# A change to a kernel

A Trainium2 kernel in raw Bass. Each change is traced through the code before it is run; then its result is given, and at the end why.

## The inputs

From the reference program:

~~~python
kernel_name = 'mk_vit_tower_cls_d1_tok_img768_r4_4b7ce9'
~~~

The reference program's inputs, by name, type and shape:

~~~text
x: float32 [64, 3, 224, 224]
cls_tok: float32 [1, 1, 192]
L0_tok_W_lin: float32 [192, 768]
L0_tok_b_lin: float32 [192]
L0_tok_cls_token: float32 [1, 192]
L0_attn_w_qkv: float32 [576, 192]
L0_attn_w_proj: float32 [192, 192]
L0_attn_b_proj: float32 [192]
L0_ffn_w_in: float32 [1024, 192]
L0_ffn_g_in: float32 [192]
L0_ffn_w_out: float32 [192, 512]
L0_ffn_g_out: float32 [512]
~~~

## The kernel

This version passes the check below. Parts that the changes do not touch are left out, as marked.

~~~python
from contextlib import ExitStack
import numpy as np
import concourse.bass as bass
from concourse import mybir
ALU = mybir.AluOpType
ACT = mybir.ActivationFunctionType
F32 = mybir.dt.float32
F32R = mybir.dt.float32r
BF16 = mybir.dt.bfloat16
AX = mybir.AxisListType
IMGS = 64
GRID = 14
PATCHES = GRID * GRID
TOKENS = PATCHES + 2
TT = TOKENS // 2
TILE = 128
TILES = IMGS * TOKENS // TILE
KDIM = 768
KC = KDIM // 128
D = 192
DC = D // 2
REST = D - 128
HEADS = 12
DH = D // HEADS
GROUPS = 3
PAIRS = HEADS // 2
QK = 2 * D
FF = 512
FC = FF // 128
# ... lines 30 to 32 left out
MAGIC = 12582912.0
BANK = 512
KEEP = 4
LATE = 1
# ... lines 37 to 40 left out
TBUF = 4
# ... lines 42 to 44 left out
VSLOT = 3
VRING = 6
VHEAD = 2 * DH
VROW = HEADS * VHEAD
DENS = HEADS * TOKENS // 22
QRING = 4 * TOKENS
ORING = 8 * TILE
def first_image(i):
    return TILE * i // TOKENS
def final_image(i):
    return (TILE * i + TILE - 1) // TOKENS
def final_tile(b):
    return (TOKENS * b + TOKENS - 1) // TILE
def half_steps():
# ... lines 59 to 78 stand in the diff
    return [when.index(s)] if s in when else []
def token_runs(i):
    runs, p = [], 0
    while p < TILE:
        half, at = divmod((TILE * i + p) % TOKENS, TT)
        n = min(TILE - p, TT - at)
# ... lines 85 to 87 left out
def qk_count(i):
    return sum(32 * len(pieces(TILE * n, TILE, QRING)) for n in range(i % 2, i + 1, 2))
def beyond(i):
    return max(0, TILE * i % XPLACES + TILE - XPLACES)
def pieces(at, size, ring):
    at %= ring
    n = min(size, ring - at)
# ... lines 95 to 101 stand in the diff
    return sum(len(token_runs(n)) for n in range(i % ring, i + 1, ring))
def tab_count(i):
    return 16 * (i // TABS + 1) + (16 * (3 * len(token_runs(0)) - 1) if i % TABS == 0 else 0)
def build(nc, ins, out):
    (x_d, wlin_d, bias_d, wqkv_d, wproj_d, bproj_d, win_d, wout_d, gin_d, gout_d,
     cos_d, sin_d, ident_d, onehot_d) = ins
    out_rows = out.rearrange("a n d -> (a n) d")
    tab_d = nc.dram_tensor("joined", (2 * TOKENS, TAB), F32, kind="Internal").ap()
    rden_d = nc.dram_tensor("rden_kept", (2, 4, GROUPS * TOKENS), F32, kind="Internal").ap()
    with ExitStack() as ctx:
        def sb(name, shape, dt=F32):
            return ctx.enter_context(nc.sbuf_tensor(name, shape, dt))
        def pb(name, shape, dt=F32):
            return ctx.enter_context(nc.psum_tensor(name, shape, dt))
# ... lines 116 to 124 stand in the diff
        ident = sb("ident", [128, 128])
        identb = sb("identb", [128, 128], BF16)
        ones = sb("ones", [128, 128])
        mhalf = sb("mhalf", [128, 1])
        wabs = sb("wabs", [128, 2])
        wmean = sb("wmean", [128, 2])
        wscale = sb("wscale", [128, 2])
        wstep = sb("wstep", [128, 2])
        xp = sb("xp", [128, KC, XPLACES + TILE])
# ... lines 134 to 147 stand in the diff
        vaug = sb("vaug", [TT, VRING, 2, VROW])
        prob = sb("prob", [TT, 2, HEADS, TOKENS])
        osb = sb("osb", [128, 2, GROUPS, TOKENS])
# ... lines 151 to 155 left out
        st1 = sb("st1", [128, TBUF, 6])
        mv1 = sb("mv1", [128, TBUF, 2])
# ... lines 158 to 160 left out
        st2 = sb("st2", [128, TBUF, 6])
        mv2 = sb("mv2", [128, TBUF, 2])
        ve2 = sb("ve2", [128, TBUF])
        rstd2 = sb("rstd2", [128, TBUF])
        u = sb("u", [128, TBUF, D])
# ... lines 166 to 168 left out
        sx = sb("sx", [128, TBUF])
# ... lines 170 to 181 stand in the diff
        ss = sb("ss", [128, TBUF])
# ... lines 183 to 194 left out
        yiT = sb("yiT", [128, 2, FC, TILE], BF16)
        score = pb("score", [128, 4, BANK])
        turn = pb("turn", [128, 4, BANK])
        turnb = turn[:, :, :].bitcast(BF16)
# ... lines 199 to 203 left out
        weights_ready = sem("weights_ready")
        wsum_ready = sem("wsum_ready")
# ... lines 206 to 214 left out
        h_ready = sem("h_ready")
        stats1 = sem("stats1")
        norm1 = sem("norm1")
# ... lines 218 to 224 stand in the diff
        qkT_cleared = sem("qkT_cleared")
# ... lines 226 to 232 stand in the diff
        nmaxT_copied = sem("nmaxT_copied")
# ... lines 234 to 240 stand in the diff
        o_copied = sem("o_copied")
# ... lines 242 to 249 left out
        h2_ready = sem("h2_ready")
        stats2 = sem("stats2")
# ... lines 252 to 260 left out
        xiT_copied = sem("xiT_copied")
        ffin_ready = sem("ffin_ready")
        tanh_ready = sem("tanh_ready")
        ag_ready = sem("ag_ready")
        y_ready = sem("y_ready")
# ... lines 266 to 272 left out
        yiT_copied = sem("yiT_copied")
# ... lines 274 to 282 stand in the diff
        def _(sp):
            def load(b):
                if b >= XSLOT:
                    sp.wait_ge(embedded, final_tile(b - XSLOT) + 1)
# ... lines 287 to 313 left out
            def place_v(i):
                sp.wait_ge(v_copied, i + 1)
                over = (TILE * (i + 1) - 1) // TOKENS - VRING
# ... lines 317 to 322 left out
            def place_qk(i):
# ... lines 324 to 326 left out
                over = (TILE * (i + 1) - 1 - QRING) // TOKENS
# ... lines 328 to 333 left out
            def place_o(b):
# ... lines 335 to 347 left out
            def place_rec(b):
# ... lines 349 to 356 left out
            def place_max(b):
                sp.wait_ge(nmaxT_copied, b + 1)
                place = TOKENS * b % QRING
# ... lines 360 to 362 left out
            def store(i):
                sp.wait_ge(out_ready, i + 1)
                if i >= TBUF:
                    sp.wait_ge(stored[i % TBUF], 16 * (i // TBUF))
                sp.dma_start(out_rows[TILE * i:TILE * (i + 1), :], h[:, i % HRING, :]).then_inc(stored[i % TBUF], 16)
# ... lines 368 to 374 left out
                load_tab(i)
# ... lines 376 to 418 stand in the diff
                if score_freed[0] is not None:
                    pe.wait_ge(*score_freed[0])
                score_freed[0] = (freed, count)
# ... lines 422 to 433 stand in the diff
                if i == 0:
# ... lines 435 to 437 left out
                for b in range(first_image(i), final_image(i) + 1):
                    if i > 0:
# ... lines 440 to 446 stand in the diff
                        pe.wait_ge(loaded_embed, 16)
                        pe.wait_ge(x_loaded[0], 16)
                    last = pe.matmul(turn[:, k, 0:D], xp[:, c, place:place + TILE], wlin[:, c, :],
                                     start=(c == 0), stop=(c == KC - 1))
                last.then_inc(embedded, 1)
            def transpose_xn(i):
# ... lines 453 to 480 stand in the diff
                    for r in range(4):
                        rows = slice(32 * r, 32 * r + 31)
                        last = pe.matmul(score[0:TT, r, t * TOKENS:(t + 1) * TOKENS],
                                         qkTr[rows, g, place + t * TT:place + (t + 1) * TT],
                                         qkTr[rows, GROUPS + g, place:place + TOKENS], start=True, stop=True)
# ... lines 486 to 492 stand in the diff
            def exp_scores(n):
                b, g = divmod(n, GROUPS)
                pe.wait_ge(nmax_placed[b % 2], 16 * GROUPS * (b // 2 + 1))
                take_score(exp_done, n + 1)
                place = TOKENS * b % QRING
                for t in range(2):
                    for r in range(4):
                        rows = slice(32 * r, 32 * r + 32)
                        last = pe.matmul(score[0:TT, r, t * TOKENS:(t + 1) * TOKENS],
# ... lines 502 to 520 stand in the diff
                        last = pe.matmul(turn[32 * r:32 * r + 32, k, 0:TOKENS], vaug[:, b % VRING, t, VHEAD * hd:VHEAD * hd + VHEAD],
                                         prob[:, t, hd, :], start=(t == 0), stop=(t == 1), skip_group_check=True)
# ... lines 523 to 529 stand in the diff
                    .then_inc(proj_ready, 1)
            def transpose_xr(i):
# ... lines 532 to 555 stand in the diff
                last.then_inc(yiT_ready, 1)
            def ffn_out(i):
# ... lines 558 to 564 stand in the diff
                last.then_inc(ffout_ready, 1)
            pe.wait_ge(setup_pool, SETUP_POOL)
            pe.wait_ge(setup_dve, 1)
# ... lines 568 to 625 stand in the diff
                    act.wait_ge(qk_placed[i % 2], qk_count(i - 2))
                act.activation(qkd[:, i % 2, :, :], turn[:, bank_of["qkT", i], 0:QK].rearrange("p (g n) -> p g n", g=GROUPS),
                               ACT.Copy).then_inc(qkT_copied, 1)
            def copy_maxT(b):
                act.wait_ge(nmaxT_ready, b + 1)
                if b >= 2:
                    act.wait_ge(nmax_placed[b % 2], 16 * GROUPS * (b // 2))
                act.activation(nmaxT[:, b % 2, :], turn[0:HEADS, bank_of["nmaxT", b], 0:TOKENS], ACT.Copy).then_inc(nmaxT_copied, 1)
            def exps(n):
                b, g = divmod(n, GROUPS)
                act.wait_ge(st_ready, n + 1)
                if b >= 1:
                    act.wait_ge(pv_ready, n - GROUPS + 1)
                act.activation(prob[:, :, 4 * g:4 * g + 4, :].rearrange("p t r n -> p r t n"),
# ... lines 640 to 650 stand in the diff
                if b >= 2:
                    act.wait_ge(den_placed[b % 2], 16 * (b // 2))
                    act.wait_ge(num_placed[b % 2], 32 * (b // 2))
                act.activation(osb[:, b % 2, g, :], turn[:, bank_of["pv", n], 0:TOKENS], ACT.Copy).then_inc(o_copied, 1)
            def copy_xiT(i):
# ... lines 656 to 662 stand in the diff
                act.wait_ge(qx, 4 * i + 4)
                if i >= 2:
                    act.wait_ge(ag_ready, i - 1)
                act.activation(th[:, i % 2, :], turn[:, bank_of["ffin", i] + 1, :], ACT.Tanh, scale=fxh[:, i % TBUF:i % TBUF + 1])\
                    .then_inc(tanh_ready, 1)
            def sum_squares(i):
                act.wait_ge(y_ready, i + 1)
                if i >= 1:
                    act.wait_ge(ss_ready, i)
                act.activation(junk[:, :], y[:, i % 2, :], ACT.Square, accum_out=ss[:, i % TBUF:i % TBUF + 1])\
                    .then_inc(ss_ready, 1)
            def round_x(i):
                act.wait_ge(qx, 4 * i + 4)
                if i >= 1:
                    act.wait_ge(xi_ready, i)
                act.activation(xr[:, :], u[:, i % TBUF, :], ACT.Copy, scale=sx[:, i % TBUF:i % TBUF + 1],
                               bias=MAGIC).then_inc(xr_ready, 1)
            def even_x(i):
                act.wait_ge(xr_ready, i + 1)
                if i >= 2:
                    act.wait_ge(xiT_ready, i - 1)
                act.activation(xi[:, i % 2, :], xr[:, :], ACT.Copy, bias=-MAGIC).then_inc(xi_ready, 1)
            def even_y(i):
                act.wait_ge(yr_ready, i + 1)
                if i >= 2:
                    act.wait_ge(yiT_ready, i - 1)
                act.activation(yi[:, i % 2, :], yr[:, :], ACT.Copy, bias=-MAGIC).then_inc(yi_ready, 1)
            def round_y(i):
                act.wait_ge(qy, 4 * i + 4)
                if i >= 1:
                    act.wait_ge(yi_ready, i)
                act.activation(yr[:, :], yg[:, i % 2, :], ACT.Copy, scale=sy[:, i % TBUF:i % TBUF + 1],
                               bias=MAGIC).then_inc(yr_ready, 1)
            def copy_yiT(i):
                act.wait_ge(yiT_ready, i + 1)
                if i >= 2:
                    act.wait_ge(ffout_ready, i - 1)
                act.activation(yiT[:, i % 2, :, :], turnb[:, bank_of["yiT", i], 0:FF].rearrange("p (c n) -> p c n", c=FC),
                               ACT.Copy).then_inc(yiT_copied, 1)
            act.dma_start(wlin[:, 0:KC // 2, :], wlin_d[:, 0:KC // 2, :]).then_inc(begun_embed, 16)
            act.dma_start(wlin[:, KC // 2:KC, :], wlin_d[:, KC // 2:KC, :]).then_inc(loaded_embed, 16)
            for copy in range(2):
                rows = tab_d[copy * TOKENS:(copy + 1) * TOKENS, :].rearrange("(h a) c -> a h c", h=2)
# ... lines 706 to 716 stand in the diff
                    act.dma_start(t[TT:128, :], d[0:128 - TT, :]).then_inc(loaded_ffn, 16)
            act.wait_ge(setup_pool, SETUP_POOL)
# ... lines 719 to 767 stand in the diff
            def scale_weights():
                dve.wait_ge(wsum_ready, 2)
                dve.tensor_scalar(wmean[:, 0:1], turn[:, bank_of["win"], 0:1], 1.0 / (2 * FF * D), EPS_Q, ALU.mult,
                                  ALU.max).then_inc(weights_ready, 1)
                dve.tensor_scalar(wmean[:, 1:2], turn[:, bank_of["wout"], 0:1], 1.0 / (FF * D), EPS_Q, ALU.mult,
                                  ALU.max).then_inc(weights_ready, 1)
                dve.wait_ge(weights_ready, 2)
                dve.reciprocal(wscale[:, :], wmean[:, :]).then_inc(setup_dve, 1)
# ... lines 776 to 782 stand in the diff
                dve.tensor_scalar(win[:, :, :], win[:, :, :], MAGIC + 1.0, MAGIC - 1.0, ALU.min, ALU.max)\
                    .then_inc(setup_dve, 1)
                dve.wait_ge(setup_dve, 8)
                dve.tensor_scalar(winq[:, :, :], win[:, :, :], MAGIC, None, ALU.subtract).then_inc(weights_ready, 1)
            def round_wout():
                dve.tensor_scalar(wout[:, :, :], wout[:, :, :], wscale[:, 1:2], MAGIC, ALU.mult, ALU.add)\
# ... lines 789 to 794 left out
            def add_bias(i):
                dve.wait_ge(embedded, i + 1)
                dve.wait_ge(tab_loaded[i % TABS], tab_count(i))
                if i >= HRING:
                    dve.wait_ge(stored[i % TBUF], 16 * ((i - HRING) // TBUF + 1))
                dve.tensor_tensor(h[:, i % HRING, :], turn[:, bank_of["embed", i], 0:D], tab[:, i % TABS, 0:D], ALU.add).then_inc(h_ready, 1)
            def stats(i, entered, st, mv, done):
                dve.wait_ge(entered, i + 1)
                dve.bn_stats(st[:, i % TBUF, :], h[:, i % HRING, :]).then_inc(done, 1)
                dve.wait_ge(done, 2 * i + 1)
                dve.bn_aggr(mv[:, i % TBUF, :], st[:, i % TBUF, :]).then_inc(done, 1)
            def row_max(n):
# ... lines 807 to 813 left out
            def invert(b):
                dve.wait_ge(den_placed[b % 2], 16 * (b // 2 + 1))
                if b >= 2:
                    dve.wait_ge(rden_stored[b % 2], 16 * (b // 2))
                dve.reciprocal(rden[:, b % 2, :], den[:, b % 2, :]).then_inc(rden_ready, 1)
            def normalise(b):
                dve.wait_ge(num_placed[b % 2], 32 * (b // 2 + 1))
                dve.wait_ge(rec_placed[b % 2], 48 * (b // 2 + 1))
                over = (TOKENS * (b + 1) - 1 - ORING) // TILE
# ... lines 823 to 827 left out
            def residual(i):
                dve.wait_ge(proj_ready, i + 1)
                dve.tensor_tensor(h[:, i % HRING, :], turn[:, bank_of["proj", i], 0:D], h[:, i % HRING, :], ALU.add).then_inc(h2_ready, 1)
            def gain_x(i):
# ... lines 832 to 838 left out
                dve.tensor_reduce(amax[:, i % TBUF:i % TBUF + 1], u[:, i % TBUF, :], AX.X, ALU.max,
                                  apply_absolute_value=True).then_inc(amax_ready, 1)
# ... lines 841 to 855 left out
            def gated(i):
                dve.wait_ge(tanh_ready, i + 1)
                dve.scalar_tensor_tensor(out=ag[:, i % 2, :], in0=th[:, i % 2, :], scalar=1.0, in1=turn[:, bank_of["ffin", i] + 1, :],
                                         op0=ALU.add, op1=ALU.mult).then_inc(ag_ready, 1)
# ... lines 860 to 863 left out
                dve.tensor_tensor(y[:, i % 2, :], ag[:, i % 2, :], turn[:, bank_of["ffin", i], :], ALU.mult).then_inc(y_ready, 1)
            def max_y(i):
                dve.wait_ge(yg_ready, i + 1)
                dve.tensor_reduce(amaxy[:, i % TBUF:i % TBUF + 1], yg[:, i % 2, :], AX.X, ALU.max,
                                  apply_absolute_value=True).then_inc(amaxy_ready, 1)
            def quant_y(i):
                dve.wait_ge(amaxy_ready, i + 1)
                dve.wait_ge(norm3, 5 * i + 5)
                quant_scalars(i, qy, amaxy, kap3, ay, ry, sy, fy, wstep[:, 1:2])
            def finish(i):
                dve.wait_ge(ffout_ready, i + 1)
                dve.wait_ge(qy, 4 * i + 4)
                dve.scalar_tensor_tensor(out=h[:, i % HRING, :], in0=turn[:, bank_of["ffout", i], 0:D],
                                         scalar=fy[:, i % FBUF:i % FBUF + 1], in1=h[:, i % HRING, :],
                                         op0=ALU.mult, op1=ALU.add).then_inc(out_ready, 1)
# ... lines 879 to 883 left out
            dve.memset(qkT[:, 0:GROUPS, :], 0.0).then_inc(qkT_cleared, 1)
            dve.memset(qkT[:, GROUPS:2 * GROUPS, :], 1.0).then_inc(qkT_cleared, 1)
            for s in range(-1, STEPS):
                if s == SUM_STEP:
                    sum_weights()
                if s == SUM_STEP + 1:
                    scale_weights()
                if s == SUM_STEP + 2:
# ... lines 892 to 929 stand in the diff
            pool.memset(mhalf[:, :], -0.5).then_inc(setup_pool, 1)
            pool.wait_ge(setup_pool, SETUP_POOL)
            def norm_x(i):
                c = slice(i % TBUF, i % TBUF + 1)
                pool.wait_ge(stats1, 2 * i + 2)
                pool.tensor_scalar(ve1[:, c], mv1[:, i % TBUF, 1:2], LN_EPS, None, ALU.add).then_inc(norm1, 1)
                pool.tensor_scalar(nm1[:, c], mv1[:, i % TBUF, 0:1], -1.0, None, ALU.mult).then_inc(norm1, 1)
# ... lines 937 to 943 left out
            def rotate(i):
# ... lines 945 to 951 left out
                src = qk[:, i % 2, :].rearrange("p (h e f) -> p h e f", e=DH // 2, f=2)
                pool.tensor_tensor(ropec[:, :].rearrange("p (h e f) -> p h e f", e=DH // 2, f=2), src, cos, ALU.mult)\
                    .then_inc(rope_parts, 1)
                pool.tensor_tensor(ropes[:, :].rearrange("p (h e f) -> p h e f", e=DH // 2, f=2), src[:, :, :, ::-1],
                                   sin, ALU.mult).then_inc(rope_parts, 1)
                pool.wait_ge(rope_parts, 2 * i + 2)
# ... lines 958 to 970 stand in the diff
                pool.tensor_scalar(ve2[:, c], mv2[:, i % TBUF, 1:2], 1.0 + NORM_EPS, LN_EPS * NORM_EPS,
                                   ALU.mult, ALU.add).then_inc(norm2, 1)
                pool.wait_ge(norm2, 2 * i + 1)
                pool.tensor_tensor(rstd2[:, c], ve2[:, c], mhalf[:, :], ALU.pow).then_inc(norm2, 1)
            def gain_y(i):
                pool.wait_ge(y_ready, i + 1)
                if i >= 2:
                    pool.wait_ge(yr_ready, i - 1)
                pool.tensor_tensor(yg[:, i % 2, :], y[:, i % 2, :], gout[:, :], ALU.mult).then_inc(yg_ready, 1)
            def norm_y(i):
                c = slice(i % TBUF, i % TBUF + 1)
                pool.wait_ge(qx, 4 * i + 4)
                pool.tensor_scalar(kap[:, c], fxh[:, c], fxh[:, c], 2.0, ALU.mult, ALU.mult).then_inc(norm3, 1)
                pool.wait_ge(norm3, 5 * i + 1)
                pool.wait_ge(ss_ready, i + 1)
                pool.tensor_scalar(vsq[:, c], ss[:, c], kap[:, c], kap[:, c], ALU.mult, ALU.mult).then_inc(norm3, 1)
                pool.wait_ge(norm3, 5 * i + 2)
                pool.tensor_scalar(vmean[:, c], vsq[:, c], 1.0 / FF, NORM_EPS, ALU.mult, ALU.add).then_inc(norm3, 1)
                pool.wait_ge(norm3, 5 * i + 3)
                pool.tensor_tensor(vpow[:, c], vmean[:, c], mhalf[:, :], ALU.pow).then_inc(norm3, 1)
# ... lines 991 to 1008 stand in the diff
    freq = np.repeat(freq, 2, axis=-1)
# ... lines 1010 to 1056 left out
~~~

## The check

Each version is built for the chip and then run in the instruction-level simulator with its race detector on. The run must end, and the outputs must be finite and agree with the reference within bounds. A version can fail by a data race, a semaphore race, a deadlock, NaN or inf, wrong values, a read of memory that it has not written, or a refusal by the build. The simulator fills memory that was never written with NaN and refuses most reads of bytes that still belong to an earlier tile. The race detector takes semaphore waits and drains, with what follows from them, as order. Queue order serves between TensorE's matmuls and transposes, except in the row-tile case below; on another engine it does not order a compute instruction's write after an earlier compute instruction's read, whatever the distance. It also counts as data races, when nothing orders them, two engines on one PSUM bank and 32-partition quadrant, reads included; two matmuls from different row tiles of one tiling mode into one bank and quadrant; and two Pool instructions in which different Q7 cores both read or both write the same 16 partitions, the cores being counted from each operand's start partition. A wait on an engine's compute instruction covers its earlier compute instructions. Most reads of SBUF or PSUM bytes last written under another tensor's name are refused, padding included.

## Change 1, to the kernel above

~~~diff
--- before.py
+++ after.py
@@ -59,20 +59,20 @@
     top, turn, soft, out = [], [], [], []
     for b in range(IMGS):
         for g in range(GROUPS):
-            top.append(max(top[-1] + 1 if top else 0, 2 * (final_tile(b) + 4) + 2))
+            top.append(max(top[-1] + 1 if top else 0, 2 * final_tile(b) + 6))
         turn.append(top[-1])
         for g in range(GROUPS):
             soft.append(max(soft[-1] + 1 if soft else 0, turn[-1] + 2))
-        out.append(soft[-1] + 7)
+        out.append(soft[-1] + 4)
     return top, turn, soft, out
 MAX_AT, NMAX_AT, EXP_AT, OUT_AT = half_steps()
 def projection_steps():
     steps = []
     for i in range(TILES):
-        steps.append(max(steps[-1] + 1 if steps else 0, (OUT_AT[final_image(i)] + -1) // 2))
+        steps.append(max(steps[-1] + 1 if steps else 0, (OUT_AT[final_image(i)] + 2) // 2))
     return steps
 PROJ_AT = projection_steps()
-STEPS = PROJ_AT[-1] + 9
+STEPS = PROJ_AT[-1] + 5
 def tile_at(s):
     return [s] if 0 <= s < TILES else []
 def at(when, s):
@@ -95,7 +95,6 @@
     return [(at, 0, n)] + ([(0, n, size - n)] if n < size else [])
 def copies(stretches, size, ring):
     return np.cumsum([len(pieces(size * n, size, ring)) for n in range(stretches)]).tolist()
-Q_COPIES = copies(TILES, TILE, QRING)
 O_COPIES = copies(IMGS, TOKENS, ORING)
 MARGINS = np.cumsum([beyond(i) > 2 for i in range(TILES)]).tolist()
 def runs_loaded(i, ring):
@@ -116,9 +115,9 @@
         def sem(name):
             return ctx.enter_context(nc.semaphore(name))
         wlin = sb("wlin", [128, KC, D])
-        wqkv = sb("wqkv", [DC, 2, 3 * D])
+        wqkv = sb("wqkv", [128, 3, 3 * DC])
         wproj = sb("wproj", [128, 2, D])
-        winq = sb("winq", [DC, 2, 2 * FF], BF16)
+        winq = sb("winq", [128, 3, FF], BF16)
         woutq = sb("woutq", [128, FC, D], BF16)
         gin = sb("gin", [128, D])
         gout = sb("gout", [128, FF])
@@ -134,14 +133,14 @@
         tab = sb("tab", [128, TABS, TAB])
         h = sb("h", [128, HRING, D])
         xn = sb("xn", [128, 2, D])
-        xT = sb("xT", [DC, 2, 2, TILE])
+        xT = sb("xT", [128, 2, 2, TILE])
         qk = sb("qk", [128, 2, QK])
         ropec = sb("ropec", [128, QK])
         ropes = sb("ropes", [128, QK])
         qkp = sb("qkp", [128, 2, QK])
         qkd = sb("qkd", [128, 2, GROUPS, TILE])
         qkT = sb("qkT", [128, 2 * GROUPS, QRING])
-        qkTr = sb("qkTr", [128, 2 * GROUPS, QRING], F32R)
+        qkTr = qkT[:, :, :].bitcast(F32R)
         nmax = sb("nmax", [TT, 2, 2, HEADS])
         nmaxT = sb("nmaxT", [HEADS, 2, TOKENS])
         vt = sb("vt", [128, VSLOT, VROW])
@@ -170,12 +169,12 @@
         fxh = sb("fxh", [128, TBUF])
         xr = sb("xr", [128, D])
         xi = sb("xi", [128, 2, D], BF16)
-        xiT = sb("xiT", [DC, TBUF, 2, TILE], BF16)
+        xiT = sb("xiT", [128, TBUF, 2, TILE], BF16)
         early = sb("early", [128, 3, 2 * FF])
         th = early[:, 0, :].rearrange("p (a f) -> p a f", a=2)
         ag = early[:, 1, :].rearrange("p (a f) -> p a f", a=2)
         y = early[:, 2, :].rearrange("p (a f) -> p a f", a=2)
-        win = early[0:DC, 0:2, :]
+        win = early[:, 0:2, :].rearrange("p a f -> p (a f)")[:, 0:3 * FF].rearrange("p (k f) -> p k f", k=3)
         wout = early[:, 2, 0:FC * D].rearrange("p (c d) -> p c d", c=FC)
         junk = sb("junk", [128, FF])
         yg = sb("yg", [128, 2, FF])
@@ -218,7 +217,7 @@
         xn_ready = sem("xn_ready")
         xnT_ready = sem("xnT_ready")
         xT_copied = sem("xT_copied")
-        qk_ready = sem("qk_ready")
+        qkv_ready = sem("qkv_ready")
         qk_copied = sem("qk_copied")
         rope_parts = sem("rope_parts")
         rope_done = sem("rope_done")
@@ -226,7 +225,6 @@
         qkT_ready = sem("qkT_ready")
         qkT_copied = sem("qkT_copied")
         qk_placed = [sem(f"qk_placed{p}") for p in range(2)]
-        qkT_rounded = sem("qkT_rounded")
         maxin_ready = sem("maxin_ready")
         max_done = sem("max_done")
         nmaxT_ready = sem("nmaxT_ready")
@@ -234,7 +232,6 @@
         nmax_placed = [sem(f"nmax_placed{p}") for p in range(2)]
         st_ready = sem("st_ready")
         exp_done = sem("exp_done")
-        v_ready = sem("v_ready")
         v_copied = sem("v_copied")
         v_placed = [sem(f"v_placed{p}") for p in range(VSLOT)]
         pv_ready = sem("pv_ready")
@@ -274,9 +271,9 @@
         ffout_ready = sem("ffout_ready")
         out_ready = sem("out_ready")
         SETUP_POOL = 2
-        ATTN_LOADS = 16 * 6
-        FFN_LOADS = 16 * 6
-        SUM_STEP = 7
+        ATTN_LOADS = 16 * 11
+        FFN_LOADS = 16 * 11
+        SUM_STEP = 5
         bank_of = {}
         block = ctx.enter_context(nc.Block())
         @block.sync
@@ -376,43 +373,43 @@
             load(2)
             load(XSLOT)
             for s in range(-1, STEPS):
-                for b in at(OUT_AT, 2 * s + 5):
-                    place_o(b)
                 for b in at(NMAX_AT, 2 * s - 1):
                     place_max(b)
-                for b in at(OUT_AT, 2 * s + 4):
+                for i in at(PROJ_AT, s - 4):
+                    store(i)
+                for i in tile_at(s - 2):
+                    place_v(i)
+                for b in at(OUT_AT, 2 * s + 2):
                     place_o(b)
-                for i in tile_at(s - 4):
-                    place_qk(i)
                 for b in at(OUT_AT, 2 * s + 3):
-                    place_rec(b)
-                for i in tile_at(s - 4):
-                    place_v(i)
+                    place_o(b)
                 for b in at(NMAX_AT, 2 * s):
                     place_max(b)
-                for b in at(OUT_AT, 2 * s + 5):
+                for b in at(OUT_AT, 2 * s + 2):
                     keep_rden(b)
-                for b in at(OUT_AT, 2 * s + 4):
+                for b in at(OUT_AT, 2 * s + 3):
                     keep_rden(b)
-                for i in tile_at(s + 1):
+                for i in tile_at(s - 2):
+                    place_qk(i)
+                for i in tile_at(s + 3):
                     prepare(i)
-                for i in at(PROJ_AT, s - 7):
-                    store(i)
-                for b in at(OUT_AT, 2 * s + 4):
+                for b in at(OUT_AT, 2 * s + 2):
+                    place_rec(b)
+                for b in at(OUT_AT, 2 * s + 3):
                     place_rec(b)
             for p in range(TBUF):
                 sp.wait_ge(stored[p], 16 * len(range(p, TILES, TBUF)))
         @block.tensor
         def _(pe):
             last_turn = [0] * 4
-            freed_by = [None] * 4
-            def take(use, size, freed, count):
-                k = min(range(5 - size), key=lambda n: (max(last_turn[n:n + size]), sum(last_turn[n:n + size])))
+            freed_by = [{}] * 4
+            def take(use, size, freed, count, kept=0):
+                k = min(range(0, 4, size), key=lambda n: (max(last_turn[n:n + size]), sum(last_turn[n:n + size])))
                 for n in range(k, k + size):
-                    if freed_by[n] is not None:
-                        pe.wait_ge(*freed_by[n])
-                    freed_by[n] = (freed, count) if freed else None
-                    last_turn[n] = len(bank_of) + 1
+                    for copied in freed_by[n]:
+                        pe.wait_ge(copied, freed_by[n][copied])
+                    freed_by[n] = {copied: count for copied in freed}
+                    last_turn[n] = len(bank_of) + 1 + kept
                 bank_of[use] = k
                 return k
             def take_score(freed, count):
@@ -422,12 +419,12 @@
             score_freed = [None]
             def weight_sums():
                 pe.wait_ge(setup_dve, 3)
-                k = take("win", 1, weights_ready, 1)
-                pe.matmul(turn[:, k, 0:1], ones[0:DC, :], wabs[0:DC, 0:1], start=True, stop=True).then_inc(wsum_ready, 1)
-                k = take("wout", 1, weights_ready, 2)
+                k = take("win", 1, (weights_ready,), 1)
+                pe.matmul(turn[:, k, 0:1], ones[:, :], wabs[:, 0:1], start=True, stop=True).then_inc(wsum_ready, 1)
+                k = take("wout", 1, (weights_ready,), 2)
                 pe.matmul(turn[:, k, 0:1], ones[:, :], wabs[:, 1:2], start=True, stop=True).then_inc(wsum_ready, 1)
             def keep_busy(s):
-                k = take(("idle", s), 1, None, 0)
+                k = take(("idle", s), 1, (), 0)
                 for c in range(KEEP):
                     pe.matmul(turn[:, k, 0:D], ident[:, :], wlin[:, c, :], start=True, stop=True)
             def embed(i):
@@ -440,7 +437,7 @@
                         pe.wait_ge(x_loaded[b % XSLOT], 16 * (b // XSLOT + 1))
                 if beyond(i) > TOKENS - PATCHES:
                     pe.wait_ge(margin_loaded, 16 * MARGINS[i])
-                k = take(("embed", i), 1, h_ready, i + 1)
+                k = take(("embed", i), 1, (h_ready,), i + 1)
                 place = TILE * i % XPLACES
                 for c in range(KC):
                     if i == 0 and c == KC // 2:
@@ -453,28 +450,32 @@
                 if i == 0:
                     pe.wait_ge(loaded_attn, ATTN_LOADS)
                 pe.wait_ge(xn_ready, i + 1)
-                k = take(("xnT", i), 1, xT_copied, i + 1)
+                k = take(("xnT", i), 1, (xT_copied,), i + 1)
                 for c in range(2):
-                    last = pe.transpose(turn[0:DC, k, c * TILE:(c + 1) * TILE], xn[:, i % 2, c * DC:(c + 1) * DC],
+                    last = pe.transpose(turn[:, k, c * TILE:(c + 1) * TILE], xn[:, i % 2, c * REST:c * REST + 128],
                                         ident[:, :])
                 last.then_inc(xnT_ready, 1)
-            def project_qk(i):
+            def project_qkv(i):
                 pe.wait_ge(xT_copied, i + 1)
-                k = take(("qk", i), 1, qk_copied, i + 1)
-                for c in range(2):
-                    last = pe.matmul(turn[:, k, 0:QK], xT[:, i % 2, c, :], wqkv[:, c, 0:QK],
-                                     start=(c == 0), stop=(c == 1))
-                last.then_inc(qk_ready, 1)
+                k = take(("qkv", i), 2, (qk_copied, v_copied), i + 1)
+                for half in range(2):
+                    pe.matmul(turn[:, k + half, 0:3 * DC], xT[:, i % 2, half, :], wqkv[:, half, :], start=True, stop=False)
+            def rest_of_qkv(i):
+                k = bank_of["qkv", i]
+                pe.matmul(turn[:, k, 0:3 * DC], xT[REST:128, i % 2, 1, :], wqkv[REST:128, 2, :], start=False, stop=True)
+                pe.matmul(turn[:, k + 1, 0:3 * DC], xT[0:REST, i % 2, 0, :], wqkv[0:REST, 2, :], start=False, stop=True)\
+                    .then_inc(qkv_ready, 1)
             def transpose_qk(i):
                 pe.wait_ge(rope_done, i + 1)
-                k = take(("qkT", i), 1, qkT_copied, i + 1)
+                k = take(("qkT", i), 1, (qkT_copied,), i + 1)
                 for c in range(GROUPS):
                     last = pe.transpose(turn[:, k, c * TILE:(c + 1) * TILE], qkp[:, i % 2, c * 128:(c + 1) * 128],
                                         ident[:, :])
                 last.then_inc(qkT_ready, 1)
             def max_scores(n):
                 b, g = divmod(n, GROUPS)
-                pe.wait_ge(qkT_rounded, Q_COPIES[final_tile(b)])
+                for i in range(max(final_tile(b) - 1, 0), final_tile(b) + 1):
+                    pe.wait_ge(qk_placed[i % 2], qk_count(i))
                 take_score(max_done, n + 1)
                 place = TOKENS * b % QRING
                 for t in range(2):
@@ -486,7 +487,7 @@
                 last.then_inc(maxin_ready, 1)
             def transpose_max(b):
                 pe.wait_ge(max_done, 3 * b + 3)
-                k = take(("nmaxT", b), 1, nmaxT_copied, b + 1)
+                k = take(("nmaxT", b), 1, (nmaxT_copied,), b + 1)
                 for t in range(2):
                     last = pe.transpose(turn[0:HEADS, k, t * TT:(t + 1) * TT], nmax[:, b % 2, t, :], ident[0:TT, 0:TT])
                 last.then_inc(nmaxT_ready, 1)
@@ -502,19 +503,12 @@
                                          qkT[rows, GROUPS + g, place + t * TT:place + (t + 1) * TT],
                                          qkT[rows, g, place:place + TOKENS], start=True, stop=True)
                 last.then_inc(st_ready, 1)
-            def project_v(i):
-                pe.wait_ge(xT_copied, i + 1)
-                k = take(("v", i), 1, v_copied, i + 1)
-                for c in range(2):
-                    last = pe.matmul(turn[:, k, 0:D], xT[:, i % 2, c, :], wqkv[:, c, QK:3 * D],
-                                     start=(c == 0), stop=(c == 1))
-                last.then_inc(v_ready, 1)
             def weigh_values(n):
                 b, g = divmod(n, GROUPS)
                 pe.wait_ge(exp_done, n + 1)
                 for i in range(TOKENS * b // TILE, final_tile(b) + 1):
                     pe.wait_ge(v_placed[i % VSLOT], 16 * runs_loaded(i, VSLOT))
-                k = take(("pv", n), 1, o_copied, n + 1)
+                k = take(("pv", n), 1, (o_copied,), n + 1)
                 for t in range(2):
                     for r in range(4):
                         hd = 4 * g + r
@@ -523,7 +517,7 @@
                 last.then_inc(pv_ready, 1)
             def project_out(i):
                 pe.wait_ge(onT_ready, O_COPIES[final_image(i)])
-                k = take(("proj", i), 1, h2_ready, i + 1)
+                k = take(("proj", i), 1, (h2_ready,), i + 1)
                 place = TILE * i % ORING
                 pe.matmul(turn[:, k, 0:D], onT[:, 0, place:place + TILE], wproj[:, 0, :], start=True, stop=False)
                 pe.matmul(turn[:, k, 0:D], onT[0:REST + 1, 1, place:place + TILE], wproj[0:REST + 1, 1, :], start=False, stop=True)\
@@ -532,24 +526,26 @@
                 if i == 0:
                     pe.wait_ge(ident_ready, 1)
                 pe.wait_ge(xi_ready, i + 1)
-                k = take(("xiT", i), 1, xiT_copied, i + 1)
+                k = take(("xiT", i), 1, (xiT_copied,), i + 1)
                 for c in range(2):
-                    last = pe.transpose(turnb[0:DC, k, c * TILE:(c + 1) * TILE], xi[:, i % 2, c * DC:(c + 1) * DC],
+                    last = pe.transpose(turnb[:, k, c * TILE:(c + 1) * TILE], xi[:, i % 2, c * REST:c * REST + 128],
                                         identb[:, :])
                 last.then_inc(xiT_ready, 1)
             def ffn_in(i):
                 if i == 0:
                     pe.wait_ge(weights_ready, 4)
                 pe.wait_ge(xiT_copied, i + 1)
-                k = take(("ffin", i), 2, y_ready, i + 1)
+                k = take(("ffin", i), 2, (y_ready,), i + 1, kept=4)
                 for half in range(2):
-                    for c in range(2):
-                        last = pe.matmul(turn[:, k + half, :], xiT[:, i % TBUF, c, :],
-                                         winq[:, c, half * FF:(half + 1) * FF], start=(c == 0), stop=(c == 1))
-                last.then_inc(ffin_ready, 1)
+                    pe.matmul(turn[:, k + half, :], xiT[:, i % TBUF, half, :], winq[:, half, :], start=True, stop=False)
+            def rest_of_ffn_in(i):
+                k = bank_of["ffin", i]
+                pe.matmul(turn[:, k, :], xiT[REST:128, i % TBUF, 1, :], winq[REST:128, 2, :], start=False, stop=True)
+                pe.matmul(turn[:, k + 1, :], xiT[0:REST, i % TBUF, 0, :], winq[0:REST, 2, :], start=False, stop=True)\
+                    .then_inc(ffin_ready, 1)
             def transpose_yr(i):
                 pe.wait_ge(yi_ready, i + 1)
-                k = take(("yiT", i), 1, yiT_copied, i + 1)
+                k = take(("yiT", i), 1, (yiT_copied,), i + 1)
                 for c in range(FC):
                     last = pe.transpose(turnb[:, k, c * TILE:(c + 1) * TILE], yi[:, i % 2, c * 128:(c + 1) * 128],
                                         identb[:, :])
@@ -558,7 +554,7 @@
                 if i == 0:
                     pe.wait_ge(weights_ready, 4)
                 pe.wait_ge(yiT_copied, i + 1)
-                k = take(("ffout", i), 1, out_ready, i + 1)
+                k = take(("ffout", i), 1, (out_ready,), i + 1)
                 for c in range(FC):
                     last = pe.matmul(turn[:, k, 0:D], yiT[:, i % 2, c, :], woutq[:, c, :],
                                      start=(c == 0), stop=(c == FC - 1))
@@ -568,58 +564,60 @@
             for s in range(-1, STEPS):
                 if s == SUM_STEP + 1:
                     weight_sums()
-                for i in tile_at(s - 3):
-                    project_qk(i)
-                for i in tile_at(s - 4):
-                    transpose_qk(i)
                 for n in at(MAX_AT, 2 * s):
                     max_scores(n)
                 for n in at(EXP_AT, 2 * s - 2):
                     weigh_values(n)
-                for i in at(PROJ_AT, s - 2):
-                    ffn_in(i)
                 for n in at(EXP_AT, 2 * s - 1):
                     weigh_values(n)
+                for i in at(PROJ_AT, s):
+                    project_out(i)
+                for i in at(PROJ_AT, s - 3):
+                    transpose_yr(i)
+                for i in tile_at(s - 1):
+                    transpose_xn(i)
                 for n in at(EXP_AT, 2 * s):
                     exp_scores(n)
-                for i in at(PROJ_AT, s):
-                    project_out(i)
-                for i in tile_at(s - 3):
-                    project_v(i)
-                for i in tile_at(s - 2):
-                    transpose_xn(i)
                 for b in at(NMAX_AT, 2 * s):
                     transpose_max(b)
+                for i in tile_at(s):
+                    embed(i)
+                for i in tile_at(s - 2):
+                    transpose_qk(i)
                 for n in at(MAX_AT, 2 * s + 1):
                     max_scores(n)
-                for i in tile_at(s):
-                    embed(i)
-                for i in at(PROJ_AT, s - 7):
-                    ffn_out(i)
-                if s >= TILES + LATE:
-                    keep_busy(s)
                 for i in at(PROJ_AT, s - 1):
-                    transpose_xr(i)
-                for i in at(PROJ_AT, s - 5):
-                    transpose_yr(i)
+                    ffn_in(i)
+                for i in tile_at(s - 1):
+                    project_qkv(i)
+                for i in at(PROJ_AT, s - 1):
+                    rest_of_ffn_in(i)
+                for i in tile_at(s - 1):
+                    rest_of_qkv(i)
                 for n in at(EXP_AT, 2 * s + 1):
                     exp_scores(n)
                 for b in at(NMAX_AT, 2 * s + 1):
                     transpose_max(b)
+                for i in at(PROJ_AT, s - 3):
+                    ffn_out(i)
+                for i in at(PROJ_AT, s):
+                    transpose_xr(i)
+                if s >= TILES + LATE:
+                    keep_busy(s)
         @block.scalar
         def _(act):
             def copy_xT(i):
                 act.wait_ge(xnT_ready, i + 1)
                 if i >= 2:
-                    act.wait_ge(qk_ready, i - 1)
-                    act.wait_ge(v_ready, i - 1)
-                act.activation(xT[:, i % 2, :, :], turn[0:DC, bank_of["xnT", i], 0:2 * TILE].rearrange("p (c n) -> p c n", c=2),
+                    act.wait_ge(qkv_ready, i - 1)
+                act.activation(xT[:, i % 2, :, :], turn[:, bank_of["xnT", i], 0:2 * TILE].rearrange("p (c n) -> p c n", c=2),
                                ACT.Copy).then_inc(xT_copied, 1)
             def copy_qk(i):
-                act.wait_ge(qk_ready, i + 1)
+                act.wait_ge(qkv_ready, i + 1)
                 if i >= 2:
                     act.wait_ge(rope_parts, 2 * (i - 1))
-                act.activation(qk[:, i % 2, :], turn[:, bank_of["qk", i], 0:QK], ACT.Copy).then_inc(qk_copied, 1)
+                act.activation(qk[:, i % 2, :].rearrange("p (a h c) -> p h a c", a=2, h=2),
+                               turn[:, bank_of["qkv", i]:bank_of["qkv", i] + 2, 0:D].rearrange("p h (a c) -> p h a c", a=2), ACT.Copy).then_inc(qk_copied, 1)
             def copy_qkT(i):
                 act.wait_ge(qkT_ready, i + 1)
                 if i >= 2:
@@ -640,11 +638,11 @@
                                score[0:TT, :, 0:2 * TOKENS].rearrange("p r (t n) -> p r t n", t=2), ACT.Exp,
                                scale=DH ** -0.5).then_inc(exp_done, 1)
             def copy_v(i):
-                act.wait_ge(v_ready, i + 1)
+                act.wait_ge(qkv_ready, i + 1)
                 if i >= VSLOT:
                     act.wait_ge(v_placed[i % VSLOT], 16 * runs_loaded(i - VSLOT, VSLOT))
-                act.activation(vt[:, i % VSLOT, 0:VROW:2],
-                               turn[:, bank_of["v", i], 0:D], ACT.Copy).then_inc(v_copied, 1)
+                act.activation(vt[:, i % VSLOT, 0:VROW:2].rearrange("p (h c) -> p h c", h=2),
+                               turn[:, bank_of["qkv", i]:bank_of["qkv", i] + 2, D:3 * DC], ACT.Copy).then_inc(v_copied, 1)
             def copy_o(n):
                 b, g = divmod(n, GROUPS)
                 act.wait_ge(pv_ready, n + 1)
@@ -656,7 +654,7 @@
                 act.wait_ge(xiT_ready, i + 1)
                 if i >= TBUF:
                     act.wait_ge(ffin_ready, i - TBUF + 1)
-                act.activation(xiT[:, i % TBUF, :, :], turnb[0:DC, bank_of["xiT", i], 0:2 * TILE].rearrange("p (c n) -> p c n", c=2),
+                act.activation(xiT[:, i % TBUF, :, :], turnb[:, bank_of["xiT", i], 0:2 * TILE].rearrange("p (c n) -> p c n", c=2),
                                ACT.Copy).then_inc(xiT_copied, 1)
             def tanh_gate(i):
                 act.wait_ge(ffin_ready, i + 1)
@@ -706,11 +704,16 @@
                 act.dma_start(rows[:, :, 0:D], bias_d[:, :, :]).then_inc(tables_joined, 16)
                 act.dma_start(rows[:, :, D:D + DH], cos_d[:, :, D:D + DH]).then_inc(tables_joined, 16)
                 act.dma_start(rows[:, :, D + DH:TAB], sin_d[:, :, D:D + DH]).then_inc(tables_joined, 16)
-            for t, d in ((ident, ident_d), (wqkv, wqkv_d), (wproj[0:DC, 0, :], wproj_d[:, 0, :]), (wproj[DC:128, 0, :], wproj_d[0:128 - DC, 1, :]),
+            def stacked(into, halves):
+                a, b = halves
+                return ((into[0:DC, 0], a[:, 0]), (into[DC:128, 0], a[0:128 - DC, 1]), (into[0:DC - REST, 1], b[REST:DC, 0]),
+                        (into[DC - REST:128, 1], b[:, 1]), (into[REST:128, 2], a[DC - REST:DC, 1]), (into[0:REST, 2], b[0:REST, 0]))
+            qkv_d = wqkv_d.rearrange("r c (a h d) -> h r c a d", a=3, h=2)
+            for t, d in (*((t.rearrange("p (a d) -> p a d", a=3), d) for t, d in stacked(wqkv, qkv_d)), (ident, ident_d), (wproj[0:DC, 0, :], wproj_d[:, 0, :]), (wproj[DC:128, 0, :], wproj_d[0:128 - DC, 1, :]),
                          (wproj[0:REST, 1, :], wproj_d[128 - DC:DC, 1, :]), (wproj[REST:REST + 1, 1, :], bproj_d[0:1, :])):
                 act.dma_start(t[...], d).then_inc(loaded_attn, 16)
             def load_ffn():
-                for t, d in ((win, win_d), (wout, wout_d)):
+                for t, d in (*stacked(win, win_d.rearrange("r c (h f) -> h r c f", h=2)), (wout, wout_d)):
                     act.dma_start(t, d).then_inc(loaded_ffn, 16)
                 for t, d in ((gin, gin_d), (gout, gout_d)):
                     act.dma_start(t[0:TT, :], d).then_inc(loaded_ffn, 16)
@@ -719,49 +722,49 @@
             for s in range(-1, STEPS):
                 if s == SUM_STEP - 3:
                     load_ffn()
+                for n in at(EXP_AT, 2 * s - 2):
+                    copy_o(n)
                 for n in at(EXP_AT, 2 * s - 1):
                     copy_o(n)
+                for i in at(PROJ_AT, s - 3):
+                    copy_yiT(i)
+                for i in tile_at(s - 1):
+                    copy_xT(i)
                 for n in at(EXP_AT, 2 * s):
                     exps(n)
-                for i in at(PROJ_AT, s - 4):
-                    round_y(i)
-                for i in at(PROJ_AT, s - 1):
-                    even_x(i)
-                for i in tile_at(s - 2):
-                    copy_xT(i)
-                for i in tile_at(s - 3):
-                    copy_v(i)
                 for b in at(NMAX_AT, 2 * s):
                     copy_maxT(b)
-                for i in at(PROJ_AT, s - 4):
-                    even_y(i)
-                for i in at(PROJ_AT, s - 1):
-                    copy_xiT(i)
-                for i in at(PROJ_AT, s - 5):
-                    copy_yiT(i)
+                for i in at(PROJ_AT, s - 2):
+                    sum_squares(i)
+                for i in tile_at(s - 2):
+                    copy_qkT(i)
+                for i in at(PROJ_AT, s):
+                    round_x(i)
+                for i in at(PROJ_AT, s):
+                    even_x(i)
+                for i in at(PROJ_AT, s - 2):
+                    round_y(i)
+                for i in tile_at(s - 1):
+                    copy_qk(i)
+                for i in tile_at(s - 1):
+                    copy_v(i)
                 for n in at(EXP_AT, 2 * s + 1):
                     exps(n)
+                for i in at(PROJ_AT, s):
+                    copy_xiT(i)
                 for b in at(NMAX_AT, 2 * s + 1):
                     copy_maxT(b)
-                for i in tile_at(s - 2):
-                    copy_qk(i)
-                for i in tile_at(s - 3):
-                    copy_qkT(i)
-                for i in at(PROJ_AT, s - 2):
-                    sum_squares(i)
-                for n in at(EXP_AT, 2 * s):
-                    copy_o(n)
                 for i in at(PROJ_AT, s - 1):
                     tanh_gate(i)
-                for i in at(PROJ_AT, s):
-                    round_x(i)
+                for i in at(PROJ_AT, s - 2):
+                    even_y(i)
         @block.vector
         def _(dve):
             def sum_weights():
                 dve.wait_ge(loaded_attn, ATTN_LOADS)
                 dve.tensor_copy(identb[:, :], ident[:, :]).then_inc(ident_ready, 1)
                 dve.wait_ge(loaded_ffn, FFN_LOADS)
-                dve.tensor_reduce(wabs[0:DC, 0:1], win[:, :, :], AX.XY, ALU.add, apply_absolute_value=True)\
+                dve.tensor_reduce(wabs[:, 0:1], win[:, :, :], AX.XY, ALU.add, apply_absolute_value=True)\
                     .then_inc(setup_dve, 1)
                 dve.tensor_reduce(wabs[:, 1:2], wout[:, :, :], AX.XY, ALU.add, apply_absolute_value=True)\
                     .then_inc(setup_dve, 1)
@@ -776,7 +779,7 @@
                 dve.tensor_scalar(wstep[:, 0:1], wmean[:, 0:1], 0.5, None, ALU.mult).then_inc(setup_dve, 1)
                 dve.tensor_scalar(wstep[:, 1:2], wmean[:, 1:2], 1.0, None, ALU.mult).then_inc(setup_dve, 1)
                 dve.wait_ge(setup_dve, 6)
-                dve.tensor_scalar(win[:, :, :], win[:, :, :], wscale[0:DC, 0:1], MAGIC, ALU.mult, ALU.add)\
+                dve.tensor_scalar(win[:, :, :], win[:, :, :], wscale[:, 0:1], MAGIC, ALU.mult, ALU.add)\
                     .then_inc(setup_dve, 1)
             def round_win():
                 dve.wait_ge(setup_dve, 7)
@@ -892,38 +895,38 @@
                     round_win()
                 if s == SUM_STEP + 3:
                     round_wout()
-                for i in tile_at(s - 1):
-                    add_bias(i)
-                for i in at(PROJ_AT, s - 8):
-                    finish(i)
-                for i in at(PROJ_AT, s - 1):
-                    gain_x(i)
+                for n in at(MAX_AT, 2 * s):
+                    row_max(n)
+                for i in at(PROJ_AT, s - 2):
+                    gated(i)
+                for i in at(PROJ_AT, s):
+                    residual(i)
+                for i in at(PROJ_AT, s):
+                    stats(i, h2_ready, st2, mv2, stats2)
+                for b in at(OUT_AT, 2 * s):
+                    normalise(b)
                 for b in at(OUT_AT, 2 * s + 1):
                     normalise(b)
+                for i in at(PROJ_AT, s):
+                    gain_x(i)
+                for i in at(PROJ_AT, s - 2):
+                    max_y(i)
+                for b in at(OUT_AT, 2 * s + 2):
+                    invert(b)
                 for b in at(OUT_AT, 2 * s + 3):
                     invert(b)
-                for b in at(OUT_AT, 2 * s + 2):
-                    invert(b)
-                for i in at(PROJ_AT, s - 1):
+                for i in at(PROJ_AT, s):
                     quant_x(i)
-                for b in at(OUT_AT, 2 * s):
-                    normalise(b)
-                for n in at(MAX_AT, 2 * s):
-                    row_max(n)
-                for i in at(PROJ_AT, s - 3):
-                    max_y(i)
-                for i in at(PROJ_AT, s - 2):
-                    gated(i)
-                for i in tile_at(s - 1):
-                    stats(i, h_ready, st1, mv1, stats1)
-                for i in at(PROJ_AT, s):
-                    residual(i)
-                for i in at(PROJ_AT, s - 3):
-                    quant_y(i)
                 for n in at(MAX_AT, 2 * s + 1):
                     row_max(n)
-                for i in at(PROJ_AT, s):
-                    stats(i, h2_ready, st2, mv2, stats2)
+                for i in tile_at(s):
+                    add_bias(i)
+                for i in tile_at(s):
+                    stats(i, h_ready, st1, mv1, stats1)
+                for i in at(PROJ_AT, s - 2):
+                    quant_y(i)
+                for i in at(PROJ_AT, s - 3):
+                    finish(i)
         @block.gpsimd
         def _(pool):
             pool.memset(vt[:, :, :], 1.0).then_inc(setup_pool, 1)
@@ -958,13 +961,6 @@
                 if i >= 2:
                     pool.wait_ge(qkT_ready, i - 1)
                 pool.tensor_tensor(qkp[:, i % 2, :], ropec[:, :], ropes[:, :], ALU.add).then_inc(rope_done, 1)
-            def round_qkT(i):
-                pool.wait_ge(qk_placed[i % 2], qk_count(i))
-                over = (TILE * (i + 1) - 1 - QRING) // TOKENS
-                if over >= 0:
-                    pool.wait_ge(maxin_ready, 3 * over + 3)
-                for place, _, n in pieces(TILE * i, TILE, QRING):
-                    pool.tensor_copy(qkTr[:, :, place:place + n], qkT[:, :, place:place + n]).then_inc(qkT_rounded, 1)
             def norm_factor(i):
                 c = slice(i % TBUF, i % TBUF + 1)
                 pool.wait_ge(stats2, 2 * i + 2)
@@ -991,18 +987,16 @@
                 pool.wait_ge(norm3, 5 * i + 4)
                 pool.tensor_tensor(kap3[:, c], vpow[:, c], kap[:, c], ALU.mult).then_inc(norm3, 1)
             for s in range(-1, STEPS):
-                for i in tile_at(s - 4):
-                    round_qkT(i)
                 for i in tile_at(s - 1):
                     norm_x(i)
+                for i in tile_at(s - 2):
+                    rotate(i)
+                for i in at(PROJ_AT, s - 2):
+                    gain_y(i)
+                for i in at(PROJ_AT, s):
+                    norm_factor(i)
                 for i in at(PROJ_AT, s - 2):
                     norm_y(i)
-                for i in tile_at(s - 2):
-                    rotate(i)
-                for i in at(PROJ_AT, s - 1):
-                    gain_y(i)
-                for i in at(PROJ_AT, s + 1):
-                    norm_factor(i)
 def rope_tables():
     inv = (np.float32(1.0) / np.float32(10000.0) ** (np.arange(0, DH, 2, dtype=np.float32) / np.float32(DH)))
     freq = np.arange(TOKENS, dtype=np.float32)[:, None] * inv.astype(np.float32)[None, :]
~~~

### Trace

1. The hunks, in order.
 - Schedule: `top` uses `2 * final_tile(b) + 6`, `out` is `soft[-1] + 4`, and `PROJ_AT` and `STEPS` move.
 - `Q_COPIES` goes.
 - `wqkv`, `winq`, `xT`, `xiT` and `win` become 128-partition stacked layouts. `qkTr` becomes a bitcast view of `qkT`.
 - Semaphores: `qkv_ready` replaces `qk_ready` and `v_ready`; `qkT_rounded` goes. The load totals become 16 * 11, and `SUM_STEP` becomes 5.
 - SP order changes.
 - PE: `take` gets aligned pairs, several freeing semaphores and `kept`. q, k and v share a two-bank projection, and `ffn_in` is split into full and 64-row parts. PE order changes.
 - ACT: copies read two banks, weights load in pieces, order changes.
 - DVE: win sums and scales cover 128 partitions; order changes.
 - Pool: `round_qkT` goes; order changes.

2. Does the stacked layout compute the same product? D = 192, DC = 96, REST = 64. The transpose slices `xn[:, i % 2, c * REST:c * REST + 128]` are features 0..127 and 64..191.
 - Half 0 uses chunk 0 in full, then `xT[REST:128, i % 2, 1, :]`, features 128..191. Half 1 uses 64..191, then `xT[0:REST, i % 2, 0, :]`, features 0..63.
 - In `stacked`, `into[0:DC, 0]` and `into[DC:128, 0]` give 0..95 and 96..127. `into[0:32, 1]` and `into[32:128, 1]` give 64..95 and 96..191. `into[64:128, 2]` takes `a[32:96, 1]`, 128..191, and `into[0:64, 2]` takes 0..63.
 
 Both halves meet each feature once. `win` holds 128 * 3 * 512 = 196608 = 192 * 1024 values, each once, so the mean still divides by `2 * FF * D`.

3. Do the load counts agree? Attention: 6 stacked, 1 `ident`, 4 `wproj`/bias, so 11. FFN: 6 stacked, `wout`, and two pieces each of `gin` and `gout`, so 11. `win` takes 1536 of the 2048 elements in rows 0 and 1 of `early`, and `wout` stays in row 2. These agree.

4. Do the 64-row matmuls break the row-tile rule? The rest at partitions 64..127 writes bank k, and the one at 0..63 writes bank k + 1. The Trainium skill's PSUM page forbids different row tiles of one tiling mode in one bank and quadrant when nothing orders them; here the two partial tiles have separate banks. Each bank's first matmul starts the group and the rest uses `start=False`, so accumulation stands.

5. Does removing `round_qkT` drop an order? `max_scores` now waits `qk_placed[i % 2]` for the last two tiles, whose counts cover both parities, before reading `qkTr`. The bytes carry `qkT`'s own name. Rows stop at `32 * r + 31`, leaving out the added row. Whether the builder demands a rounding producer for float32r is not shown. The lines of `place_qk` that guard reuse are left out.

6. Bank reuse: `take` issues `pe.wait_ge(copied, ...)` for the previous holder of the chosen bank before the new work. Can a chosen bank be freed only after an ACT instruction that itself needs the new work? The end of a PE step runs `ffn_in`, `project_qkv`, `transpose_max` at 2s + 1, `ffn_out`, `transpose_xr`. The end of an ACT step runs `exps` at 2s + 1, `copy_xiT`, `copy_maxT` at 2s + 1. PE therefore makes the odd max transpose before the xi transpose, while ACT copies them the other way round. That matters only if both take one bank.

7. Bank choice in a step with all five. Let L be `len(bank_of)` before `ffn_in`; older entries are at most about L.
 - `ffin` takes a pair: L + 1 + 4 = L + 5 on both banks.
 - `qkv` takes the other pair: L + 2 on both.
 - `nmaxT` sees L+5, L+5, L+2, L+2, takes the first `qkv` bank, sets it to L + 3, with `{nmaxT_copied: b + 1}`.
 - `ffout` takes the second `qkv` bank: L + 4.
 - `xiT` sees L+5, L+5, L+3, L+4 and takes the `nmaxT` bank.
 
 So `transpose_xr(i)` waits on `nmaxT_copied >= b + 1`. It comes to whether such a step occurs.

8. The schedule by hand. `final_tile` for b = 0..8: 1, 3, 4, 6, 7, 9, 10, 12, 13. `top` starts at 8, 12, 15, 18, 21, 24, 27, 30, 33, so `turn` is 10, 14, 17, 20, 23, 26, 29, 32, 35. `soft` ends at 14, 18, 21, 24, 27, 30, 33, 36, 39, and `out` is 18, 22, 25, 28, 31, 34, 37, 40, 43. `final_image` for i = 0..9: 0, 1, 1, 2, 3, 3, 4, 5, 5, 6. `PROJ_AT` is 10, 12, 13, 14, 15, 16, 17, 18, 19, 20.
 - turn 17, s = 8: no projection yet.
 - turn 23, s = 11: no `PROJ_AT` equals 11, so no xi transpose.
 - turn 29, s = 14: i = 3 at `transpose_xr`, but `PROJ_AT` 11 is absent, so no `ffout`; `xiT` takes the second `qkv` bank at L + 2. This closes.
 - turn 35, s = 17: `transpose_max(8)`; `ffn_in(5)` (16), `ffn_out(3)` (14), `transpose_xr(6)` (17), and `project_qkv(16)`. All five are present.

9. Follow s = 17. PE reaches `transpose_xr(6)`, passes `xi_ready`, and waits `nmaxT_copied >= 9`. That ninth increment is `copy_maxT(8)` on ACT, placed by `at(NMAX_AT, 2 * s + 1)` after `copy_xiT(6)`. `copy_xiT(6)` waits `xiT_ready >= 7`, raised only by `transpose_xr(6)`. Could an earlier increment serve? `copy_maxT(0..7)` gives 8, and `copy_maxT(8)` has no other call. Could ACT pass its wait? The Trainium skill describes ScalarE's queue as strict FIFO, so nothing behind `copy_xiT(6)` runs. The cycle is closed on the two queues alone and no timing opens it.

10. Are the other late takes held likewise? `kept=4` keeps `ffin` banks out of reach until the next step, where `gated` needs only the earlier `max_scores`. `ffout` takes a `qkv` bank, freed by `copy_qk` and `copy_v`, which stand before `copy_xiT` on ACT. Neither adds a cycle.

11. The layout, counts and accumulation hold. The unseen float32r handling stays an open risk, at build time. The certain fault on every schedule is the cycle at step 17 between `transpose_xr(6)` and `copy_maxT(8)`, so the run is expected to stop there with PE and ACT waiting on each other.

Verdict before the run: it deadlocks (chance of passing: 4 in 100).

### Result

The version deadlocked.

~~~text
DeadlockException: Deadlock detected!
simulate(): machine quiescent with 9 timeline(s) still parked — deadlock:
  Core 0: PE waits for ACT, ACT waits for PE.
  Core 0: PE is stuck at I-4134 (Matmult, kernel.py:531): nmaxT_copied (Sem144) is 8 and must be >= 9. ACT I-15299 (Activation, kernel.py:631) would add 1, but comes 3 instructions after I-15295, where ACT is stuck; 55 more instructions would add to it.
  Core 0: ACT is stuck at I-15295 (EventSemaphore, just before kernel.py:657): xiT_ready (Sem177) is 6 and must be >= 7. PE I-4135 (Matmult, kernel.py:531) would add 1, but comes 1 instruction after I-4134, where PE is stuck; 92 more instructions would add to it.
  Core 0: SP is stuck at I-374 (DMACopy, kernel.py:285): embedded (Sem125) is 18 and must be >= 19. PE I-4206 (Matmult, kernel.py:446) would add 1, but comes 58 instructions after I-4134, where PE is stuck; 80 more instructions would add to it.
  Core 0: PL is stuck at I-26032 (EventSemaphore, just before kernel.py:975): y_ready (Sem182) is 5 and must be >= 6. DVE I-20483 (TensorTensor, kernel.py:867) would add 1, but comes 4 instructions after I-20476, where DVE is stuck; 93 more instructions would add to it.
  Core 0: DVE is stuck at I-20476 (EventSemaphore, just before kernel.py:814): maxin_ready (Sem141) is 27 and must be >= 28. PE I-4146 (Matmult, kernel.py:484) would add 1, but comes 10 instructions after I-4134, where PE is stuck; 164 more instructions would add to it.
~~~

## Trying a fix

Step 9 found it: PE at I-4134, `transpose_xr(6)`, needs `nmaxT_copied` 9 from ACT's I-15299, `copy_maxT(8)`; ACT at I-15295, before `copy_xiT(6)`, needs `xiT_ready` 7 from PE's I-4135. The repair puts ACT's two copies in PE's transpose order, keeping the bank rotation.

~~~diff
--- before.py
+++ after.py
@@ -751,8 +751,8 @@
                 for n in at(EXP_AT, 2 * s + 1):
                     exps(n)
+                for b in at(NMAX_AT, 2 * s + 1):
+                    copy_maxT(b)
                 for i in at(PROJ_AT, s):
                     copy_xiT(i)
-                for b in at(NMAX_AT, 2 * s + 1):
-                    copy_maxT(b)
                 for i in at(PROJ_AT, s - 1):
                     tanh_gate(i)
~~~

`copy_maxT(8)` now needs only `transpose_max(8)`, which PE issues before `transpose_xr(6)`, and a `row_max` that waits for no later ACT work. The bank is then freed and `copy_xiT(6)` follows. No count or space changes. Steps beyond 17 have not run, so a later ring-reuse race or another bank pairing could still show; the printed orders of those steps reveal no second cycle. Chance of passing: 86 in 100.

The patched version passed the check.

The pass bears out the forecast: the whole schedule ran, and no later race or cycle showed. The patch cures the fault by a reorder alone, with no wait added and nothing of the change undone. What it gives up is the earlier place of `copy_xiT`, now held behind the odd `copy_maxT`. That `row_max` needs no later ACT work rested on its left-out body. `copy_maxT(8)` needs one thing more than the forecast named: it also waits on `nmax_placed[b % 2]` for SP's `place_max(6)`, and the pass shows that this wait closes no cycle. The patched version was not run on a chip.

## Why change 1 failed

Two in-order queues may take shared work in different orders, but they lock when a job on one waits for the other's copy of an earlier job and that copy stands behind the copy of the waiting job. At step 17 the shared bank made `transpose_xr(6)` such a job. The Trainium skill's TensorE page calls ScalarE strict FIFO and lets only LDWEIGHTS move ahead on TensorE. The passing kernel also copied xi before the odd maxima, but its PE ran `transpose_xr` before the odd `transpose_max`, so both queues agreed. A chip would hang too (not run).

The trace in hindsight. The verdict was right, and steps 6 to 9 decided it; their schedule, projection steps and bank ages hold when recounted. Step 10 says that `gated` "needs only the earlier `max_scores`", but it also has `dve.wait_ge(tanh_ready, i + 1)`; that wait adds no cycle, as the patched version shows. Step 5 left open whether the builder wants a rounding producer for float32r and did not see the guards in `place_qk`; the build went through and the patched version passed, which settles both for the check. The pass supports steps 2 to 4 likewise.

To carry over. When a change alters the bank choice, or the order of work on PE or on an engine that empties its rotating banks, run the bank choice by hand for each kind of step in which two uses can take one bank. Check that the copy which frees the bank does not stand behind a copy of work that PE issues only after that wait.
